# A change to a kernel

A Trainium2 kernel in raw Bass. Each change is traced through the code before it is run; then its result is given, and at the end why.

## The inputs

From the reference program:

~~~python
kernel_name = 'mk_prb_d1_jaxref_r4_4ffff2'
~~~

The reference program's inputs, by name, type and shape:

~~~text
L0_attn_x: float32 [16, 512, 256]
L0_attn_log_lambda: float32 [64]
L0_attn_B_w: float32 [64, 256]
L0_attn_C_w: float32 [256, 64]
L0_attn_D_skip: float32 [256]
L0_attn_ssm_norm_w: float32 [256]
L0_attn_ffn_norm_w: float32 [256]
L0_attn_w1: float32 [688, 256]
L0_attn_w2: float32 [256, 688]
L0_attn_w3: float32 [688, 256]
L0_ffn_gate_w: float32 [32, 256]
L0_ffn_gate_bias: float32 [32]
L0_ffn_w_gate: float32 [32, 128, 256]
L0_ffn_w_up: float32 [32, 128, 256]
L0_ffn_w_down: float32 [32, 256, 128]
L0_ffn_sh_gate: float32 [256, 256]
L0_ffn_sh_up: float32 [256, 256]
L0_ffn_sh_down: float32 [256, 256]
~~~

## The kernel

This version passes the check below. Parts that the changes do not touch are left out, as marked.

~~~python
from contextlib import ExitStack
import concourse.bass as bass
from concourse import mybir
P = 128
F32 = mybir.dt.float32
BF16 = mybir.dt.bfloat16
U32 = mybir.dt.uint32
ALU = mybir.AluOpType
ACT = mybir.ActivationFunctionType
AX_X = mybir.AxisListType.X
ds = bass.ds
D = 256
DC = D // P
N_STATE = 64
D_FF = 688
FT = -(-D_FF // P)
E = 32
NG = 8
EG = E // NG
TOP_GROUPS = 4
K = 8
INNER = 128
SHARED = 256
ROUTE_SCALE = 2.5
LN_EPS = 1e-5
RMS_EPS = 1e-6
WEXP = 3 * D
ROW = D + E
GT = 4
G = GT * P
class Steps:
    def __init__(self, eng, sem):
        self.eng, self.sem, self.n = eng, sem, 0
    def done(self, ins):
        ins.then_inc(self.sem, 1)
        self.n += 1
    def wait(self):
        self.eng.wait_ge(self.sem, self.n)
def build(nc, x, log_lambda, BT, CT, D_skip, ssm_w, ssm_w_col, ffn_w_col, w13T, w2T, gateT, gate_bias, wexp,
          shguT, shdT, out):
    T = x.shape[0]
    NT = T // P
    GROUPS = T // G
    HALVES = 2
    HT = NT // HALVES
    HW = HT * E
    NTILE = HT * K + E
    PAIRS = NTILE // 2
    ALL = HALVES * PAIRS
    NSLOT = NTILE * P
    SPAN = NSLOT + E * P
    TE_C = -(-NTILE // P)
    RING = 4
    CH = FT + SHARED // P
    HALF = CH // 2
    FIRST = 9
    LATE = range(FIRST, GROUPS)
    QUARTER = HT // 4
    assert GROUPS == 16 and NT == 64 and CH == 8 and NTILE % 2 == 0
    sorted_rows = [nc.dram_tensor(f"sorted_rows{h_}", [SPAN, ROW], F32).ap() for h_ in range(HALVES)]
    results = [nc.dram_tensor(f"results{h_}", [NSLOT, D], F32).ap() for h_ in range(HALVES)]
    parts = nc.dram_tensor("parts", [T, D], F32).ap()
    te_dram = nc.dram_tensor("te_dram", [HALVES, 2, P * TE_C], U32).ap()
    with ExitStack() as ctx:
        def sb(name, shape, dt=F32):
            return ctx.enter_context(nc.sbuf_tensor(name, shape, dt))
        def sem(name):
            return ctx.enter_context(nc.semaphore(name))
        def sems(name, n):
            return [sem(f"{name}{j}") for j in range(n)]
        big = sb("big", [P, E * WEXP])
        AT_X = 11264
        AT_ROWS = AT_X + 4 * GT * D
        assert AT_ROWS + HT * ROW == E * WEXP
        xr = [big[:, AT_X + j * GT * D:AT_X + (j + 1) * GT * D].rearrange("p (t d) -> p t d", d=D) for j in range(4)]
        xe = sb("xe", [P, HT * ROW])
        rows_of = [big[:, AT_ROWS:].rearrange("p (t w) -> p t w", w=ROW), xe[:, :].rearrange("p (t w) -> p t w", w=ROW)]
        gathered_at = [xe[:, j * K * D:(j + 1) * K * D].rearrange("p (k d) -> p k d", d=D) for j in range(RING)]
        part_tile = [xe[:, (RING * K + j) * D:(RING * K + j + 1) * D] for j in range(RING)]
        w13 = sb("w13", [P, 2, DC, D_FF])
        w2 = sb("w2", [P, FT, D])
        shgu = sb("shgu", [P, 2, DC, SHARED])
        shd = sb("shd", [P, SHARED // P, D])
        bT = sb("bT", [P, DC, N_STATE])
        cT = sb("cT", [N_STATE, D])
        gT = sb("gT", [P, DC, E])
        skip_w = sb("skip_w", [P, D])
        ssmw_col = sb("ssmw_col", [P, DC])
# ... lines 89 to 94 left out
        before = sb("before", [P, P], BF16)
# ... lines 96 to 98 left out
        rms_eps = sb("rms_eps", [P, 1])
        slots = sb("slots", [P, NT, K], U32)
        te_row = sb("te_row", [1, 2 * HALVES * NTILE], U32)
        te_u = sb("te_u", [P, 2, TE_C], U32)
        bn6 = sb("bn6", [P, 2, GT, 6])
        mv = sb("mv", [P, NT, 2])
        rstd = sb("rstd", [P, NT])
        nmr = sb("nmr", [P, NT])
        rinv = sb("rinv", [P, NT])
        ssz = sb("ssz", [P, GT])
        rz = sb("rz", [P, GT])
        at = [0]
        def scratch(n):
            at[0] += n
            assert at[0] <= AT_X
            return big[:, at[0] - n:at[0]]
        logits = scratch(NT * E)
        scores = scratch(NT * E)
        sc, work, sel, table, wt = (scratch(HW) for _ in range(5))
        masked, slot_t, repl = table, table, work
# ... lines 119 to 136 left out
        def te(a):
            return a.rearrange("p (t e) -> p t e", e=E)
        def scores_of(h):
            return te(scores)[:, h * HT:(h + 1) * HT, :]
        ARENA = 9472
        arena = sb("arena", [P, ARENA])
        at[0] = 0
        def take(n):
            at[0] += n
            assert at[0] <= ARENA
            return arena[:, at[0] - n:at[0]]
# ... lines 148 to 154 left out
        HR = 3
# ... lines 156 to 173 left out
        ps = ctx.enter_context(nc.psum_tensor("ps", [P, 8, 512], F32))
# ... lines 175 to 206 left out
        te_ready = sem("te_ready")
        te_stored = sems("te_stored", HALVES)
        te_loaded = sem("te_loaded")
        xn_ready = sem("xn_ready")
# ... lines 211 to 217 left out
        x1_ready = sem("x1_ready")
        x_used = sem("x_used")
        rms_z_ready = sem("rms_z_ready")
        z_ready = sem("z_ready")
# ... lines 222 to 226 left out
        down_done = sem("down_done")
        part_ready = sem("part_ready")
        part_stored = sems("part_stored", 2)
        scattered = [sems(f"scattered{h_}_", 4) for h_ in range(HALVES)]
        wexp_loaded = sem("wexp_loaded")
        rows_loaded = sems("rows_loaded", RING)
        rposed = sem("rposed")
        rT_ready = sem("rT_ready")
        wgu_ready = sem("wgu_ready")
        egu_ready = sem("egu_ready")
        eg_ready = sem("eg_ready")
        eh_ready = sem("eh_ready")
        ey_ready = sem("ey_ready")
        ey_act = sem("ey_act")
        ey_dve = sem("ey_dve")
        ey_stored = sems("ey_stored", RING)
        gathered = sems("gathered", RING)
        part_loaded = sems("part_loaded", RING)
        summed = sem("summed")
        out_stored = sems("out_stored", RING)
        block = ctx.enter_context(nc.Block())
        CONSTS = 13
        WEXP_LOADS = 1 + 1 + 4
        def f_rows(s):
            return P if s < CH - 1 else D_FF - (FT - 1) * P
        def group_rows(t, g):
            return t[g * G:(g + 1) * G, :].rearrange("(t p) d -> p t d", p=P)
        def xn_of(g):
            if g in LATE:
                return xn_late
            return rows_of[g // 8][:, g % 8 * GT:(g % 8 + 1) * GT, 0:D]
        def x_of(g):
            return xr[g % 4]
        def part_of(g):
            return part_late[g % 3] if g in LATE else part_early[g % 2]
        def pair_rows(of_halves, n):
            at_row = n % PAIRS * 2 * P
            return of_halves[n // PAIRS][at_row:at_row + 2 * P, :].rearrange("(s p) w -> p s w", p=P)
        def combine_after(n):
            return [i for i in range(HT) if PAIRS + 6 + i * 13 // 3 == n]
        def results_stored(eng, pairs):
            for q in range(RING):
                eng.wait_ge(ey_stored[q], 16 * len(range(q, pairs, RING)))
        def scattered_all(eng, half):
            for j in range(4):
                eng.wait_ge(scattered[half][j], 16 * K * QUARTER)
        @block.sync
        def _(sp):
            def load_x(n, g):
                sp.dma_start(xr[n % 4], group_rows(x, g)).then_inc(x_loaded[n % 4], 16)
            def load_x_a0(n):
                if n >= 4:
                    sp.wait_ge(a0_xn_dve, n - 3)
                    sp.wait_ge(a0_xn_act, n - 3)
                load_x(n, n % GROUPS)
            for n in range(8):
                load_x_a0(n)
            for dst, src in ((bT[:, :, :], BT), (ssmw_col[:, :], ssm_w_col),
# ... lines 285 to 293 left out
                sp.dma_start(dst, src).then_inc(consts_loaded, 16)
            for n in range(8, GROUPS + 4):
                load_x_a0(n)
            sp.wait_ge(routing_consts_made, 1)
            for half in range(HALVES):
                sp.dma_start(sorted_rows[half][HT * K * P:NSLOT, :]
                             .rearrange("(t p) w -> p t w", p=P),
                             pad_row.unsqueeze(1).to_broadcast([P, E, ROW])).then_inc(padded[half], 16)
            def store_padding(half, es):
                sp.wait_ge(starts_ready, half + 1)
                sp.wait_ge(padded[half], 16)
                for e in es:
                    start = sp.value_load(pad_starts[half][0:1, e:e + 1], min_val=0, max_val=SPAN - P)
                    sp.dma_start(sorted_rows[half][ds(start, P), :], pad_row).then_inc(padded[half], 16)
            def turn_tile_experts(half):
                sp.wait_ge(te_ready, half + 1)
                sp.dma_start(te_dram[half].rearrange("k (p c) -> p k c", c=TE_C), te_u[:, :, :]
                             ).then_inc(te_stored[half], 16)
                sp.wait_ge(te_stored[half], 16)
                for k in range(2):
                    at_row = (k * HALVES + half) * NTILE
                    sp.dma_start(te_row[:, at_row:at_row + NTILE], te_dram[half, k:k + 1, 0:NTILE]
                                 ).then_inc(te_loaded, 16)
            def load_wexp(lo, hi):
                sp.dma_start(big[:, lo:hi], wexp[:, lo:hi]).then_inc(wexp_loaded, 16)
            def store_part(g):
                sp.wait_ge(part_ready, g + 1)
                sp.dma_start(group_rows(parts, g), part_of(g)).then_inc(part_stored[g % 2], 16)
            store_padding(0, range(E // 2))
            for g in range(FIRST - 1):
                if g + 4 < FIRST:
                    sp.wait_ge(x_used, g + 1)
                    load_x(g + 4, g + 4)
                store_part(g)
                if g == 1:
# ... lines 329 to 333 left out
                if g == 5:
# ... lines 335 to 338 left out
                    load_wexp(0, AT_X)
            sp.wait_ge(x_used, FIRST)
            load_wexp(AT_X, AT_ROWS)
            sp.wait_ge(xposed, FIRST)
            for j in range(4):
                sp.wait_ge(scattered[0][j], 16 * K * QUARTER)
                load_wexp(AT_ROWS + j * QUARTER * ROW, AT_ROWS + (j + 1) * QUARTER * ROW)
            store_part(FIRST - 1)
            def load_rows(n):
                sp.dma_start(rows[n % RING], pair_rows(sorted_rows, n)).then_inc(rows_loaded[n % RING], 16)
            def load_part(i):
                if i >= RING:
                    sp.wait_ge(summed, i - RING + 1)
                sp.dma_start(part_tile[i % RING], parts[i * P:(i + 1) * P, :]).then_inc(part_loaded[i % RING], 16)
            def store_out(i):
                sp.wait_ge(summed, i + 1)
                sp.dma_start(out[i * P:(i + 1) * P, :], gathered_at[i % RING][:, 0, :]).then_inc(out_stored[i % RING], 16)
            sp.wait_ge(zposed, FIRST)
            sp.wait_ge(gu_ready, CH * (FIRST - 1) + 2)
            sp.wait_ge(rms_z_ready, FIRST)
            for n in range(RING):
                load_rows(n)
            for par in range(2):
                sp.wait_ge(part_stored[par], 16 * len(range(par, FIRST, 2)))
            for n in range(ALL):
                sp.wait_ge(ey_act, n + 1)
                sp.wait_ge(ey_dve, n + 1)
                sp.dma_start(pair_rows(results, n), ey[n % RING]).then_inc(ey_stored[n % RING], 16)
                if n + RING == PAIRS:
                    scattered_all(sp, 1)
                if n + RING < ALL:
                    load_rows(n + RING)
                for i in combine_after(n + 6):
                    load_part(i)
                for i in combine_after(n - 2):
                    store_out(i)
            assert not combine_after(ALL - 2) and not combine_after(ALL - 1)
            sp.wait_ge(wgu_ready, ALL)
            for g in range(FIRST, FIRST + 4):
                load_x(g, g)
            for i in range(HT, HT + GT):
                load_part(i)
            for g in LATE:
                for t in range(GT):
                    store_out((g - 1) * GT + t)
                    if t == 2 and g + 4 < GROUPS:
                        sp.wait_ge(x_used, g + 1)
                        load_x(g + 4, g + 4)
            for t in range(GT):
                store_out((GROUPS - 1) * GT + t)
            for q in range(RING):
                sp.wait_ge(out_stored[q], 16 * (NT // RING))
        @block.gpsimd
        def _(pool):
            step = Steps(pool, pool_step)
            step.done(nc.gpsimd.memset(ident[:, :], 0.0))
            step.done(nc.gpsimd.memset(before[:, :], 1.0))
            nc.gpsimd.memset(ones_bf[:, :], 1.0)
            nc.gpsimd.memset(zeros_bf[:, :], 0.0)
            nc.gpsimd.memset(ln_eps[:, :], LN_EPS)
            nc.gpsimd.memset(rms_eps[:, :], RMS_EPS)
            step.wait()
            nc.gpsimd.affine_select(out=ident[:, :], in_=ident[:, :], compare_op=ALU.not_equal, fill=1.0, base=0,
                                    pattern=[[-1, P]], channel_multiplier=1)
            nc.gpsimd.affine_select(out=before[:, :], in_=before[:, :], compare_op=ALU.is_gt, fill=0.0, base=0,
                                    pattern=[[1, P]], channel_multiplier=-1).then_inc(consts_made, 1)
            nc.gpsimd.memset(pad_row, 0.0)
            step.done(nc.gpsimd.memset(restart_et, 1.0))
            nc.gpsimd.iota(tile_u, pattern=[[1, TE_C]], base=0, channel_multiplier=TE_C)
            nc.gpsimd.iota(unused_u, pattern=[[1, E]], base=NTILE, channel_multiplier=0)
            step.wait()
            nc.gpsimd.memset(restart_et.rearrange("p (e t) -> p e t", t=HT)[:, :, 0:1], 0.0
                             ).then_inc(routing_consts_made, 1)
            pool.wait_ge(starts_ready, 1)
            pool.wait_ge(padded[0], 16)
            for e in range(E // 2, E):
                start = pool.value_load(pad_starts[0][0:1, e:e + 1], min_val=0, max_val=SPAN - P)
                pool.dma_start(sorted_rows[0][ds(start, P), :], pad_row).then_inc(padded_by_pool, 16)
            pool.wait_ge(padded_by_pool, 16 * (E // 2))
            pool.wait_ge(padded[0], 16 * (E // 2 + 1))
            for half in range(HALVES):
                if half:
                    pool.wait_ge(padded[1], 16 * (E + 1))
                pool.wait_ge(routing_done, half + 1)
                for t in range(HT):
                    for k in range(K):
                        pool.indirect_dma_start(
                            out=sorted_rows[half],
                            out_offset=bass.IndirectOffsetOnAxis(ap=slots[:, half * HT + t, k:k + 1], axis=0),
                            in_=rows_of[half][:, t, :], in_offset=None).then_inc(scattered[half][t // QUARTER], 16)
            scattered_all(pool, 1)
            for half in range(HALVES):
                results_stored(pool, PAIRS * (half + 1))
                for i in range(half * HT, (half + 1) * HT):
                    if i >= RING:
                        pool.wait_ge(out_stored[i % RING], 16 * (i // RING))
                    for k in range(K):
                        pool.indirect_dma_start(
                            out=gathered_at[i % RING][:, k, :], out_offset=None, in_=results[half],
                            in_offset=bass.IndirectOffsetOnAxis(ap=slots[:, i, k:k + 1], axis=0)
                        ).then_inc(gathered[i % RING], 16)
        @block.scalar
        def _(act):
            step = Steps(act, act_step)
            act.dma_start(gT[:, :, :], gateT).then_inc(router_loaded, 16)
            act.wait_ge(consts_made, 1)
            def a0_std(g):
                act.wait_ge(var_ready, g + 1)
                nc.scalar.activation(rstd[:, g * GT:(g + 1) * GT], mv[:, g * GT:(g + 1) * GT, 1], ACT.Sqrt,
                                     bias=ln_eps[:, :]).then_inc(std_ready, 1)
            def a0_normalise(g):
                act.wait_ge(nmr_ready, g + 1)
                for t in range(GT // 2, GT):
                    i = g * GT + t
                    last = nc.scalar.activation(xn_a0(g)[:, t, :], xr[g % 4][:, t, :],
                                                ACT.Identity, bias=nmr[:, i:i + 1], scale=rstd[:, i:i + 1])
                last.then_inc(a0_xn_act, 1)
            def xn_a0(g):
                return rows_of[g // 8][:, g % 8 * GT:(g % 8 + 1) * GT, 0:D]
            def a0_copy(g):
                act.wait_ge(a0_xposed, g + 1)
                for c in range(DC):
                    last = nc.scalar.activation(a0_xT[g % 2][:, c, :], ps[:, 2 * (g % 2) + c, :], ACT.Copy)
                last.then_inc(a0_xT_ready, 1)
            def a0_copy_products(g):
                act.wait_ge(a0_products_ready, g + 1)
                nc.scalar.activation(a0_lT[g % 2], ps[0:E, 4 + g % 2, :], ACT.Copy).then_inc(a0_lT_ready, 1)
            def a0_keep_logits(g):
                act.wait_ge(a0_logits_ready, g + 1)
                nc.scalar.activation(logits[:, g * GT * E:(g + 1) * GT * E], ps[:, 6 + g % 2, 0:GT * E], ACT.Copy
                                     ).then_inc(logits_kept, 1)
            for g in range(-3, GROUPS):
                if 0 <= g + 2 < GROUPS:
                    a0_normalise(g + 2)
                if 0 <= g + 1 < GROUPS:
                    a0_copy(g + 1)
                if 0 <= g + 3 < GROUPS:
                    a0_std(g + 3)
                if g >= 0:
# ... lines 478 to 483 left out
            def xT_copy(n):
                act.wait_ge(xposed, n + 1)
                for c in range(DC):
                    last = nc.scalar.activation(xT[:, c, :], ps[:, c, :], ACT.Copy)
                last.then_inc(xT_ready, 1)
            def rms_z(n):
                act.wait_ge(x1_ready, n + 1)
                for t in range(GT):
                    last = nc.scalar.activation(z[:, t, :], x1[:, t, :], ACT.Square, accum_out=ssz[:, t:t + 1])
                step.done(last)
                step.wait()
                nc.scalar.activation(ssz[:, :], ssz[:, :], ACT.Sqrt, bias=rms_eps[:, :], scale=1.0 / D
                                     ).then_inc(rms_z_ready, 1)
            def zT_copy(n):
                act.wait_ge(zposed, n + 1)
                for c in range(DC):
                    last = nc.scalar.activation(zT[:, c, :], ps[:, c, :], ACT.Copy)
                last.then_inc(zT_ready, 1)
            def gate_tile(g, s):
                c = CH * g + s
                act.wait_ge(gu_ready, c + 1)
                if c >= 2:
                    act.wait_ge(h_made, c - 1)
                m = f_rows(s)
                nc.scalar.activation(gate[s % 2][0:m, :], ps[0:m, 2 + 2 * (s % 2), :], ACT.Silu
                                     ).then_inc(gate_ready, 1)
            def act_group(g, more):
                for s in range(CH):
                    gate_tile(g, s)
                    if more and s == 1:
                        xT_copy(g + 1)
                    if more and s == 5:
                        rms_z(g + 1)
                if more:
                    zT_copy(g + 1)
            xT_copy(0)
            act.wait_ge(consts_loaded, 16 * CONSTS)
            nc.scalar.activation(lam[:, :], loglam[:, :], ACT.Sigmoid).then_inc(lam_ready, 1)
            act.wait_ge(logits_kept, GROUPS)
            nc.scalar.activation(scores, logits, ACT.Sigmoid).then_inc(scores_ready, 1)
            rms_z(0)
# ... lines 525 to 528 left out
            def load_experts(n):
                act.load(regs[n // 2 % 3], te_row[0:1, HALVES * NTILE + 2 * n:HALVES * NTILE + 2 * n + 4])
            def rT_copy(n):
                act.wait_ge(rposed, n + 1)
                nc.scalar.activation(rT[n % 2], ps[:, n % 2, :], ACT.Copy).then_inc(rT_ready, 1)
            def e_gate(n):
                act.wait_ge(egu_ready, n + 1)
                nc.scalar.activation(
                    eg[n % 2], ps[:, 2 + n % 2, :].rearrange("p (s u i) -> p s u i", s=2, u=2)[:, :, 0, :], ACT.Silu
                ).then_inc(eg_ready, 1)
            def e_out(n):
                e = act.snap(regs[n // 2 % 3][2 * (n % 2)], min_val=0, max_val=E - 1)
                act.wait_ge(ey_ready, n + 1)
                if n >= RING:
                    act.wait_ge(ey_stored[n % RING], 16 * (n // RING))
                nc.scalar.activation(ey[n % RING][:, 0, :], ps[:, 4 + 2 * (n % 2), 0:D], ACT.Copy,
                                     scale=rows[n % RING][:, 0, ds(e + D, 1)]).then_inc(ey_act, 1)
            act.wait_ge(te_loaded, 16 * 2 * HALVES)
            for par in range(2):
                act.wait_ge(part_stored[par], 16 * len(range(par, FIRST, 2)))
            rT_copy(0)
            for n in range(ALL):
# ... lines 551 to 557 left out
            e_out(ALL - 1)
            act.wait_ge(ey_dve, ALL)
            xT_copy(FIRST)
            results_stored(act, ALL)
# ... lines 562 to 566 left out
        def _(dve):
            step = Steps(dve, dve_step)
            tt, tsc = nc.vector.tensor_tensor, nc.vector.tensor_scalar
            def do(ins):
                step.done(ins)
                step.wait()
            def a0_stats(g):
                dve.wait_ge(x_loaded[g % 4], 16 * (g // 4 + 1))
                for t in range(GT):
                    last = nc.vector.bn_stats(bn6[:, g % 2, t, :], xr[g % 4][:, t, :])
                do(last)
                for t in range(GT):
                    last = nc.vector.bn_aggr(mv[:, g * GT + t, :], bn6[:, g % 2, t, :])
                do(last)
                dve.sem_inc(var_ready, 1)
            def normalise(dst, src, g, tiles):
                for t in range(tiles):
                    i = g * GT + t
                    last = tsc(dst[:, t, :], src[:, t, :], rstd[:, i:i + 1], nmr[:, i:i + 1], ALU.mult, ALU.add)
                return last
            def a0_normalise(g):
                of_g = slice(g * GT, (g + 1) * GT)
                dve.wait_ge(std_ready, g + 1)
                do(nc.vector.reciprocal(rstd[:, of_g], rstd[:, of_g]))
                do(nc.vector.scalar_tensor_tensor(nmr[:, of_g], mv[:, of_g, 0], -1.0, rstd[:, of_g],
                                                  ALU.mult, ALU.mult))
                dve.sem_inc(nmr_ready, 1)
                normalise(rows_of[g // 8][:, g % 8 * GT:(g % 8 + 1) * GT, 0:D], xr[g % 4], g, GT // 2
                          ).then_inc(a0_xn_dve, 1)
# ... lines 596 to 600 left out
            def r_pairs(half):
                dve.wait_ge(scores_ready, 1)
                dve.wait_ge(routing_consts_made, 1)
                do(tt(te(sc), scores_of(half), bias_row[:, :].unsqueeze(1).to_broadcast([P, HT, E]), ALU.add))
                v = [sc.rearrange("p (n j) -> p n j", j=EG)[:, :, j] for j in range(EG)]
                tt(hi01, v[0], v[1], ALU.max)
                tt(lo01, v[0], v[1], ALU.min)
                tt(hi23, v[2], v[3], ALU.max)
                do(tt(lo23, v[2], v[3], ALU.min))
            def r_groups():
                tt(gs, hi01, hi23, ALU.max)
                do(tt(lo01, lo01, lo23, ALU.max))
                do(tt(hi01, hi01, hi23, ALU.min))
                do(tt(hi01, hi01, lo01, ALU.max))
                do(tt(gs, gs, hi01, ALU.add))
                for g in range(NG):
                    last = nc.vector.memset(rank_tg[:, :, g:g + 1], float(NG - 1 - g))
                do(last)
            def r_ranks(s):
                do(tt(beats_tg[:, :, 0:NG - s], gs_tg[:, :, 0:NG - s], gs_tg[:, :, s:NG], ALU.is_ge))
                do(tt(rank_tg[:, :, s:NG], rank_tg[:, :, s:NG], beats_tg[:, :, 0:NG - s], ALU.add))
                do(tt(rank_tg[:, :, 0:NG - s], rank_tg[:, :, 0:NG - s], beats_tg[:, :, 0:NG - s], ALU.subtract))
            def r_mask():
                do(tsc(beats, rank, float(TOP_GROUPS), None, ALU.is_lt))
                do(tt(masked.rearrange("p (n j) -> p n j", j=EG), sc.rearrange("p (n j) -> p n j", j=EG),
                      beats.unsqueeze(2).to_broadcast([P, HT * NG, EG]), ALU.mult))
            def r_top8(b):
                for j in range(8):
                    last = nc.vector.max(max8[:, b % 2, j, :], te(masked)[:, 8 * b + j, :])
                do(last)
                for j in range(8):
                    t = 8 * b + j
                    last = nc.vector.match_replace(te(repl)[:, t, :], max8[:, b % 2, j, :], te(masked)[:, t, :], -1e30)
                step.done(last)
            def r_select():
                step.wait()
                tt(sel_et.rearrange("p (e t) -> p t e", t=HT), te(repl), te(masked), ALU.not_equal
                   ).then_inc(sel_et_ready, 1)
                do(tt(sel, repl, masked, ALU.not_equal))
            def r_slots(half, b):
                r = slice(512 * b, 512 * (b + 1))
                counts, ranks = ps[:, 2 + 2 * b, :], ps[:, 3 + 2 * b, :]
                dve.wait_ge(ranks_ready, 2 * half + b + 1)
                do(nc.vector.tensor_tensor_scan(work[:, r], restart_et, counts, 0.0, ALU.mult, ALU.add))
                do(nc.vector.tensor_copy(ne[:, b * 512 // HT:(b + 1) * 512 // HT],
                                         work[:, r].rearrange("p (e t) -> p e t", t=HT)[:, :, HT - 1]))
                do(tt(work[:, r], work[:, r], counts, ALU.subtract))
                step.done(tt(work[:, r], work[:, r], ranks, ALU.add))
                step.wait()
                dve.sem_inc(ranks_used, 1)
            def r_bases(half):
# ... lines 652 to 666 left out
                do(tsc(base, base, float(P), 1.0, ALU.mult, ALU.add))
                tsc(pad_starts[half], full, float(P), None, ALU.mult).then_inc(starts_ready, 1)
            def r_slot_table(half):
                do(tt(te(slot_t).rearrange("p t e -> p e t"), work.rearrange("p (e t) -> p e t", t=HT),
                      base.unsqueeze(2).to_broadcast([P, E, HT]), ALU.add))
                do(tt(slot_t, slot_t, sel, ALU.mult))
                for t in range(HT):
                    last = nc.vector.max(top_slots[:, t * K:(t + 1) * K], te(slot_t)[:, t, :])
                do(last)
                step.done(tsc(slots[:, half * HT:(half + 1) * HT, :].rearrange("p t k -> p (t k)"), top_slots, -1.0,
                              None, ALU.add))
            def r_weights(half):
                do(tt(te(wt), scores_of(half), te(sel), ALU.mult))
                do(nc.vector.tensor_reduce(den, te(wt), AX_X, ALU.add))
                do(tsc(den, den, 1e-20, None, ALU.add))
                do(nc.vector.reciprocal(den, den))
                do(tsc(den, den, ROUTE_SCALE, None, ALU.mult))
                do(tt(rows_of[half][:, :, D:ROW], te(wt), den.unsqueeze(2).to_broadcast([P, HT, E]), ALU.mult))
                dve.sem_inc(routing_done, 1)
            def r_tile_experts(half):
                do(nc.vector.tensor_copy(tile_f, tile_u))
                do(tt(te_cmp, tile_f.unsqueeze(2).to_broadcast([P, TE_C, E]),
                      endt.unsqueeze(1).to_broadcast([P, TE_C, E]), ALU.is_ge))
                do(nc.vector.tensor_reduce(te_f, te_cmp, AX_X, ALU.add))
                do(tsc(te_f, te_f, float(E - 1), None, ALU.min))
                if half:
                    dve.wait_ge(te_stored[half - 1], 16)
                tsc(te_u[:, 0, :], te_f, float(WEXP), None, ALU.mult)
                do(nc.vector.tensor_copy(te_u[:, 1, :], te_f))
                dve.sem_inc(te_ready, 1)
# ... lines 697 to 711 left out
            def route(g, s):
                if g == 0:
                    r_choice(0, s)
                for half, after in ((0, 1), (1, 4)):
                    if g == after and s == 0:
                        r_slot_table(half)
                        r_weights(half)
                    if g == after and s == 1:
                        r_tile_experts(half)
                k = (CH * g + s - 12) // 2
                if 0 <= k < 8 and s % 2 == 0:
                    r_choice(1, k)
            def route_late(g):
                if g in (0, 3):
                    half = g // 3
                    r_slots(half, 0)
                    r_slots(half, 1)
                    r_bases(half)
            def a1_norm(g):
                if g in LATE:
                    dve.wait_ge(x_loaded[g % 4], 16 * ((GROUPS + g) // 4 + 1))
                    normalise(xn_late, x_of(g), g, GT).then_inc(xn_ready, 1)
            def bu_scale(n):
                dve.wait_ge(bu_ready, n + 1)
                tt(bu, ps[:, 0, 0:GT * N_STATE].rearrange("p (t n) -> p t n", n=N_STATE),
                   rinv[:, n * GT:(n + 1) * GT].unsqueeze(2).to_broadcast([P, GT, N_STATE]), ALU.mult
                   ).then_inc(bu_scaled, 1)
            def scan(n):
                dve.wait_ge(buT_ready, n + 1)
                nc.vector.tensor_tensor_scan(hs, lam_b[:, :], ps[0:N_STATE, 1, :], 0.0, ALU.mult, ALU.add
                                             ).then_inc(hs_ready, 1)
            def make_x1(n):
                for t in range(GT):
                    last = nc.vector.scalar_tensor_tensor(z[:, t, :], xn_of(n)[:, t, :],
                                                          rinv[:, n * GT + t:n * GT + t + 1],
                                                          skip_w[:, :], ALU.mult, ALU.mult)
                do(last)
                do(tt(z, z, xn_of(n), ALU.add))
                dve.wait_ge(y_ready, n + 1)
                for b in range(2):
                    last = tt(x1[:, 2 * b:2 * b + 2, :], z[:, 2 * b:2 * b + 2, :],
                              ps[:, b, :].rearrange("p (t d) -> p t d", d=D), ALU.add)
                last.then_inc(x1_ready, 1)
                dve.wait_ge(x1_ready, n + 1)
                dve.wait_ge(x_loaded[n % 4], 16 * ((GROUPS + n) // 4 + 1))
                if 2 <= n < FIRST:
                    dve.wait_ge(part_stored[n % 2], 16 * (n // 2))
                tt(part_of(n), x_of(n), x1, ALU.add).then_inc(x_used, 1)
            def make_z(n):
                dve.wait_ge(rms_z_ready, n + 1)
                do(nc.vector.reciprocal(rz[:, :], ssz[:, :]))
                for t in range(GT):
                    last = tsc(z[:, t, :], x1[:, t, :], rz[:, t:t + 1], None, ALU.mult)
                last.then_inc(z_ready, 1)
            def h_tile(g, s):
                c = CH * g + s
                m = f_rows(s)
                dve.wait_ge(gate_ready, c + 1)
                if c >= HR:
                    dve.wait_ge(down_done, c - HR + 1)
                tt(h[c % HR][0:m, :], gate[s % 2][0:m, :], ps[0:m, 3 + 2 * (s % 2), :], ALU.mult).then_inc(h_made, 1)
            def finish_part(g):
                dve.wait_ge(down_done, CH * (g + 1))
                for b in range(2):
                    last = tt(part_of(g)[:, 2 * b:2 * b + 2, :], part_of(g)[:, 2 * b:2 * b + 2, :],
                              ps[:, 6 + b, :].rearrange("p (t d) -> p t d", d=D), ALU.add)
                step.done(last)
                step.wait()
                dve.sem_inc(part_ready, 1)
            def combine(i):
                y = gathered_at[i % RING]
                dve.wait_ge(gathered[i % RING], 16 * K * (i // RING + 1))
                do(tt(y[:, 0:4, :], y[:, 0:4, :], y[:, 4:8, :], ALU.add))
                do(tt(y[:, 0:2, :], y[:, 0:2, :], y[:, 2:4, :], ALU.add))
                do(tt(y[:, 0, :], y[:, 0, :], y[:, 1, :], ALU.add))
                if i // GT in LATE:
                    rest = part_of(i // GT)[:, i % GT, :]
                else:
                    dve.wait_ge(part_loaded[i % RING], 16 * (i // RING + 1))
                    rest = part_tile[i % RING]
                tt(y[:, 0, :], y[:, 0, :], rest, ALU.add).then_inc(summed, 1)
            def dve_group(g, more):
                if more:
                    a1_norm(g + 1)
                for s in range(CH):
                    h_tile(g, s)
                    if g < FIRST:
                        route(g, s)
                    elif s % 2 == 1:
                        combine((g - 1) * GT + s // 2)
                    if more and s == 2:
                        bu_scale(g + 1)
                    if more and s == 3:
                        scan(g + 1)
                    if more and s == 4:
                        make_x1(g + 1)
                    if more and s == 6:
                        make_z(g + 1)
                finish_part(g)
                if g < FIRST:
                    route_late(g)
            do(tt(rinv[:, :], mv[:, :, 1], rstd[:, :], ALU.mult))
            tt(rinv[:, :], rinv[:, :], rstd[:, :], ALU.mult).then_inc(ms_x_ready, 1)
            dve.wait_ge(consts_loaded, 16 * CONSTS)
            for c in range(DC):
                last = tsc(bT[:, c, :], bT[:, c, :], ssmw_col[:, c:c + 1], None, ALU.mult)
            last.then_inc(bT_folded, 1)
            do(nc.vector.memset(lam_b[:, :], 1.0))
# ... lines 820 to 823 left out
            dve.wait_ge(lam_ready, 1)
            do(tsc(lam_b[:, :], lam_b[:, :], lam[:, :], None, ALU.mult))
            scan(0)
            for c in range(DC):
                for m in range(2):
                    last = tsc(w13[:, m, c, :], w13[:, m, c, :], ffnw_col[:, c:c + 1], None, ALU.mult)
            last.then_inc(w13_folded, 1)
            make_x1(0)
# ... lines 832 to 836 left out
            def load_tables(n):
                dve.load(offsets[n // 2 % 3], te_row[0:1, 2 * n:2 * n + 4])
                dve.load(experts[n // 2 % 3], te_row[0:1, HALVES * NTILE + 2 * n:HALVES * NTILE + 2 * n + 4])
            def copy_weights(n):
                if n >= 2:
                    dve.wait_ge(egu_ready, n - 1)
                for s in range(2):
                    at_w = dve.snap(offsets[n // 2 % 3][2 * (n % 2) + s], min_val=0, max_val=(E - 1) * WEXP)
                    last = nc.vector.tensor_copy(wgu[n % 2][:, s, :], big[:, ds(at_w, 4 * INNER)])
                last.then_inc(wgu_ready, 1)
            def e_hidden(n):
                dve.wait_ge(eg_ready, n + 1)
                if n >= 2:
                    dve.wait_ge(ey_ready, n - 1)
                tt(eh[n % 2], eg[n % 2], ps[:, 2 + n % 2, :].rearrange("p (s u i) -> p s u i", s=2, u=2)[:, :, 1, :],
                   ALU.mult).then_inc(eh_ready, 1)
            def e_out(n):
                e = dve.snap(experts[n // 2 % 3][2 * (n % 2) + 1], min_val=0, max_val=E - 1)
                dve.wait_ge(ey_ready, n + 1)
                if n >= RING:
                    dve.wait_ge(ey_stored[n % RING], 16 * (n // RING))
                tsc(ey[n % RING][:, 1, :], ps[:, 5 + 2 * (n % 2), 0:D], rows[n % RING][:, 1, ds(e + D, 1)], None,
                    ALU.mult).then_inc(ey_dve, 1)
            dve.wait_ge(te_loaded, 16 * 2 * HALVES)
            dve.wait_ge(wexp_loaded, 16 * WEXP_LOADS)
            for par in range(2):
                dve.wait_ge(part_stored[par], 16 * len(range(par, FIRST, 2)))
            load_tables(0)
            copy_weights(0)
            for n in range(ALL):
                if n + 1 < ALL:
                    if n % 2 == 1:
                        load_tables(n + 1)
                    copy_weights(n + 1)
                e_hidden(n)
                if n >= 1:
                    e_out(n - 1)
                for i in combine_after(n):
                    combine(i)
            e_out(ALL - 1)
            dve.wait_ge(ey_act, ALL)
            a1_norm(FIRST)
            bu_scale(FIRST)
            scan(FIRST)
            make_x1(FIRST)
            make_z(FIRST)
            results_stored(dve, ALL)
            for g in LATE:
                dve_group(g, g + 1 < GROUPS)
            for t in range(GT):
                combine((GROUPS - 1) * GT + t)
        @block.tensor
        def _(pe):
            mm, tp = nc.tensor.matmul, nc.tensor.transpose
            def a0_transpose(g):
                pe.wait_ge(a0_xn_dve, g + 1)
                pe.wait_ge(a0_xn_act, g + 1)
                src = rows_of[g // 8][:, g % 8 * GT:(g % 8 + 1) * GT, 0:D]
                for c in range(DC):
                    for t in range(GT):
                        last = tp(ps[:, 2 * (g % 2) + c, t * P:(t + 1) * P], src[:, t, c * P:(c + 1) * P], ident[:, :])
                last.then_inc(a0_xposed, 1)
            def a0_router(g):
                pe.wait_ge(a0_xT_ready, g + 1)
                for c in range(DC):
                    last = mm(ps[0:E, 4 + g % 2, :], gT[:, c, :], a0_xT[g % 2][:, c, :], start=c == 0, stop=c == DC - 1)
                last.then_inc(a0_products_ready, 1)
            def a0_logits(g):
                pe.wait_ge(a0_lT_ready, g + 1)
                if g >= 2:
                    pe.wait_ge(logits_kept, g - 1)
                for t in range(GT):
                    last = tp(ps[:, 6 + g % 2, t * E:(t + 1) * E], a0_lT[g % 2][:, t * P:(t + 1) * P], ident[0:E, 0:E])
                last.then_inc(a0_logits_ready, 1)
            pe.wait_ge(consts_made, 1)
            pe.wait_ge(router_loaded, 16)
            a0_transpose(0)
            for g in range(GROUPS):
                if g + 1 < GROUPS:
                    a0_transpose(g + 1)
                a0_router(g)
                if g >= 1:
                    a0_logits(g - 1)
            a0_logits(GROUPS - 1)
            def rank_product(half, b):
                cols = sel_et[:, 512 * b:512 * (b + 1)]
                mm(ps[:, 2 + 2 * b, :], ones_bf[:, :], cols, start=True, stop=True)
                mm(ps[:, 3 + 2 * b, :], before[:, :], cols, start=True, stop=True).then_inc(ranks_ready, 1)
            def transpose_group(src, posed):
                for c in range(DC):
                    for t in range(GT):
                        last = tp(ps[:, c, t * P:(t + 1) * P], src[:, t, c * P:(c + 1) * P], ident[:, :])
                last.then_inc(posed, 1)
            def transpose_x(n):
                if n in LATE:
                    pe.wait_ge(xn_ready, n - FIRST + 1)
                transpose_group(xn_of(n), xposed)
            def transpose_z(n):
                pe.wait_ge(z_ready, n + 1)
                transpose_group(z, zposed)
            def bu_product(n):
                pe.wait_ge(xT_ready, n + 1)
                for t in range(GT):
                    for c in range(DC):
                        last = mm(ps[:, 0, t * N_STATE:(t + 1) * N_STATE], xT[:, c, t * P:(t + 1) * P],
                                  bT[:, c, :], start=c == 0, stop=c == DC - 1)
                last.then_inc(bu_ready, 1)
            def bu_transpose(n):
                pe.wait_ge(bu_scaled, n + 1)
                for t in range(GT):
                    last = tp(ps[0:N_STATE, 1, t * P:(t + 1) * P], bu[:, t, :], ident[:, :])
                last.then_inc(buT_ready, 1)
            def y_product(n):
                pe.wait_ge(hs_ready, n + 1)
                for t in range(GT):
                    last = mm(ps[:, t // 2, (t % 2) * D:(t % 2 + 1) * D], hs[:, t * P:(t + 1) * P], cT[:, :],
                              start=True, stop=True)
                last.then_inc(y_ready, 1)
# ... lines 955 to 967 left out
            def down_product(g, s):
                c = CH * g + s
                pe.wait_ge(h_made, c + 1)
                if s == 0:
                    if g > 0:
                        pe.wait_ge(part_ready, g)
                    for b in range(2):
                        mm(ps[:, 6 + b, :], zeros_bf[:, :],
# ... lines 976 to 982 left out
            def pe_group(g, more):
# ... lines 984 to 1003 left out
                if g in (0, 3):
# ... lines 1005 to 1007 left out
                    rank_product(g // 3, 1)
            pe.wait_ge(a0_xT_ready, GROUPS)
            transpose_x(0)
            pe.wait_ge(bT_folded, 1)
# ... lines 1012 to 1016 left out
            transpose_z(0)
            pe.wait_ge(logits_kept, GROUPS)
            for g in range(FIRST):
                pe_group(g, g + 1 < FIRST)
            regs = [[pe.alloc_register(f"offset{j}_{k}") for k in range(4)] for j in range(3)]
            def load_offsets(n):
                pe.load(regs[n // 2 % 3], te_row[0:1, 2 * n:2 * n + 4])
            def r_transpose(n):
                pe.wait_ge(rows_loaded[n % RING], 16 * (n // RING + 1))
                for s in range(2):
                    for c in range(DC):
                        j = 2 * s + c
                        last = tp(ps[:, n % 2, j * P:(j + 1) * P], rows[n % RING][:, s, c * P:(c + 1) * P], ident[:, :])
                last.then_inc(rposed, 1)
# ... lines 1031 to 1042 left out
            def e_down(n):
                if n >= 2:
                    pe.wait_ge(ey_act, n - 1)
                    pe.wait_ge(ey_dve, n - 1)
                pe.wait_ge(eh_ready, n + 1)
                for s in range(2):
                    at_w = pe.snap(regs[n // 2 % 3][2 * (n % 2) + s], min_val=0, max_val=(E - 1) * WEXP)
                    last = mm(ps[:, 4 + 2 * (n % 2) + s, 0:D], eh[n % 2][:, s, :], big[:, ds(at_w + 2 * D, D)],
                              start=True, stop=True)
                last.then_inc(ey_ready, 1)
            pe.wait_ge(te_loaded, 16 * 2 * HALVES)
            pe.wait_ge(zT_ready, FIRST)
            pe.wait_ge(part_ready, FIRST)
            r_transpose(0)
            pe.wait_ge(wexp_loaded, 16 * WEXP_LOADS)
# ... lines 1058 to 1070 left out
            transpose_z(FIRST)
            pe.wait_ge(ey_act, ALL)
            pe.wait_ge(ey_dve, ALL)
            for g in LATE:
                pe_group(g, g + 1 < GROUPS)
def kernel(**inputs):
# ... lines 1077 to 1080 left out
    def split(m):
        return m.reshape(-1, P, m.shape[1]).transpose(1, 0, 2)
# ... lines 1083 to 1104 left out
    args = [nc.dram_tensor(k, v.shape, mybir.dt.from_np(v.dtype), kind="ExternalInput").ap()
            for k, v in arrays.items()]
    out = nc.dram_tensor("out", arrays["in_x"].shape, F32, kind="ExternalOutput").ap()
# ... lines 1108 to 1111 left out
~~~

## The check

Each version is built for the chip and then run in the instruction-level simulator with its race detector on. The run must end, and the outputs must be finite and agree with the reference within bounds. A version can fail by a data race, a semaphore race, a deadlock, NaN or inf, wrong values, a read of memory that it has not written, or a refusal by the build. The simulator fills memory that was never written with NaN and refuses most reads of bytes that still belong to an earlier tile. The race detector takes semaphore waits and drains, with what follows from them, as order. Queue order serves between TensorE's matmuls and transposes, except in the row-tile case below; on another engine it does not order a compute instruction's write after an earlier compute instruction's read, whatever the distance. It also counts as data races, when nothing orders them, two engines on one PSUM bank and 32-partition quadrant, reads included; two matmuls from different row tiles of one tiling mode into one bank and quadrant; and two Pool instructions in which different Q7 cores both read or both write the same 16 partitions, the cores being counted from each operand's start partition. A wait on an engine's compute instruction covers its earlier compute instructions. Most reads of SBUF or PSUM bytes last written under another tensor's name are refused, padding included.

## Change 1, to the kernel above

~~~diff
--- before.py
+++ after.py
@@ -75,8 +75,7 @@
         xr = [big[:, AT_X + j * GT * D:AT_X + (j + 1) * GT * D].rearrange("p (t d) -> p t d", d=D) for j in range(4)]
         xe = sb("xe", [P, HT * ROW])
         rows_of = [big[:, AT_ROWS:].rearrange("p (t w) -> p t w", w=ROW), xe[:, :].rearrange("p (t w) -> p t w", w=ROW)]
-        gathered_at = [xe[:, j * K * D:(j + 1) * K * D].rearrange("p (k d) -> p k d", d=D) for j in range(RING)]
-        part_tile = [xe[:, (RING * K + j) * D:(RING * K + j + 1) * D] for j in range(RING)]
+        acc = [xe[:, j * GT * D:(j + 1) * GT * D].rearrange("p (t d) -> p t d", d=D) for j in range(RING)]
         w13 = sb("w13", [P, 2, DC, D_FF])
         w2 = sb("w2", [P, FT, D])
         shgu = sb("shgu", [P, 2, DC, SHARED])
@@ -240,9 +239,8 @@
         ey_act = sem("ey_act")
         ey_dve = sem("ey_dve")
         ey_stored = sems("ey_stored", RING)
-        gathered = sems("gathered", RING)
+        gathered = [sems(f"gathered{j}_", GT) for j in range(RING)]
         part_loaded = sems("part_loaded", RING)
-        summed = sem("summed")
         out_stored = sems("out_stored", RING)
         block = ctx.enter_context(nc.Block())
         CONSTS = 13
@@ -262,8 +260,9 @@
         def pair_rows(of_halves, n):
             at_row = n % PAIRS * 2 * P
             return of_halves[n // PAIRS][at_row:at_row + 2 * P, :].rearrange("(s p) w -> p s w", p=P)
-        def combine_after(n):
-            return [i for i in range(HT) if PAIRS + 6 + i * 13 // 3 == n]
+        def sums_gathered(eng, g, k):
+            for t in range(GT):
+                eng.wait_ge(gathered[g % RING][t], 16 * (K * (g // RING) + k))
         def results_stored(eng, pairs):
             for q in range(RING):
                 eng.wait_ge(ey_stored[q], 16 * len(range(q, pairs, RING)))
@@ -346,13 +345,12 @@
             store_part(FIRST - 1)
             def load_rows(n):
                 sp.dma_start(rows[n % RING], pair_rows(sorted_rows, n)).then_inc(rows_loaded[n % RING], 16)
-            def load_part(i):
-                if i >= RING:
-                    sp.wait_ge(summed, i - RING + 1)
-                sp.dma_start(part_tile[i % RING], parts[i * P:(i + 1) * P, :]).then_inc(part_loaded[i % RING], 16)
-            def store_out(i):
-                sp.wait_ge(summed, i + 1)
-                sp.dma_start(out[i * P:(i + 1) * P, :], gathered_at[i % RING][:, 0, :]).then_inc(out_stored[i % RING], 16)
+            def store_out(g):
+                if g < FIRST:
+                    sums_gathered(sp, g, K)
+                else:
+                    sp.wait_ge(part_ready, g + 1)
+                sp.dma_start(group_rows(out, g), acc[g % RING]).then_inc(out_stored[g % RING], 16)
             sp.wait_ge(zposed, FIRST)
             sp.wait_ge(gu_ready, CH * (FIRST - 1) + 2)
             sp.wait_ge(rms_z_ready, FIRST)
@@ -368,26 +366,17 @@
                     scattered_all(sp, 1)
                 if n + RING < ALL:
                     load_rows(n + RING)
-                for i in combine_after(n + 6):
-                    load_part(i)
-                for i in combine_after(n - 2):
-                    store_out(i)
-            assert not combine_after(ALL - 2) and not combine_after(ALL - 1)
             sp.wait_ge(wgu_ready, ALL)
             for g in range(FIRST, FIRST + 4):
                 load_x(g, g)
-            for i in range(HT, HT + GT):
-                load_part(i)
             for g in LATE:
-                for t in range(GT):
-                    store_out((g - 1) * GT + t)
-                    if t == 2 and g + 4 < GROUPS:
-                        sp.wait_ge(x_used, g + 1)
-                        load_x(g + 4, g + 4)
-            for t in range(GT):
-                store_out((GROUPS - 1) * GT + t)
-            for q in range(RING):
-                sp.wait_ge(out_stored[q], 16 * (NT // RING))
+                if g + 4 < GROUPS:
+                    sp.wait_ge(x_used, g + 1)
+                    load_x(g + 4, g + 4)
+                store_out(g - 1)
+            store_out(GROUPS - 1)
+            for j in range(RING):
+                sp.wait_ge(out_stored[j], 16 * (GROUPS // RING))
         @block.gpsimd
         def _(pool):
             step = Steps(pool, pool_step)
@@ -427,16 +416,43 @@
                             out_offset=bass.IndirectOffsetOnAxis(ap=slots[:, half * HT + t, k:k + 1], axis=0),
                             in_=rows_of[half][:, t, :], in_offset=None).then_inc(scattered[half][t // QUARTER], 16)
             scattered_all(pool, 1)
-            for half in range(HALVES):
-                results_stored(pool, PAIRS * (half + 1))
-                for i in range(half * HT, (half + 1) * HT):
-                    if i >= RING:
-                        pool.wait_ge(out_stored[i % RING], 16 * (i // RING))
-                    for k in range(K):
+            def load_part(g):
+                if g >= RING:
+                    pool.wait_ge(out_stored[g % RING], 16 * (g // RING))
+                pool.dma_start(acc[g % RING], group_rows(parts, g)).then_inc(part_loaded[g % RING], 16)
+            def gather_sums(g):
+                if g < FIRST:
+                    pool.wait_ge(part_loaded[g % RING], 16 * (g // RING + 1))
+                else:
+                    pool.wait_ge(out_stored[g % RING], 16 * (g // RING))
+                for k in range(K):
+                    for t in range(GT):
+                        if k:
+                            pool.wait_ge(gathered[g % RING][t], 16 * (K * (g // RING) + k))
                         pool.indirect_dma_start(
-                            out=gathered_at[i % RING][:, k, :], out_offset=None, in_=results[half],
-                            in_offset=bass.IndirectOffsetOnAxis(ap=slots[:, i, k:k + 1], axis=0)
-                        ).then_inc(gathered[i % RING], 16)
+                            out=acc[g % RING][:, t, :], out_offset=None, in_=results[g // (GROUPS // HALVES)],
+                            in_offset=bass.IndirectOffsetOnAxis(ap=slots[:, g * GT + t, k:k + 1], axis=0),
+                            compute_op=ALU.add if k or g < FIRST else ALU.bypass
+                        ).then_inc(gathered[g % RING][t], 16)
+            def store_sums(g):
+                sums_gathered(pool, g, K)
+                pool.dma_start(group_rows(out, g), acc[g % RING]).then_inc(out_stored[g % RING], 16)
+            for par in range(2):
+                pool.wait_ge(part_stored[par], 16 * len(range(par, FIRST, 2)))
+            for g in range(RING):
+                load_part(g)
+            results_stored(pool, PAIRS)
+            for g in range(FIRST - 1):
+                gather_sums(g)
+                if g >= 1:
+                    store_sums(g - 1)
+                if g >= 2 and g + 2 < FIRST:
+                    load_part(g + 2)
+            store_sums(FIRST - 2)
+            load_part(FIRST - 1)
+            results_stored(pool, ALL)
+            for g in range(FIRST - 1, GROUPS):
+                gather_sums(g)
         @block.scalar
         def _(act):
             step = Steps(act, act_step)
@@ -771,25 +787,17 @@
                     dve.wait_ge(down_done, c - HR + 1)
                 tt(h[c % HR][0:m, :], gate[s % 2][0:m, :], ps[0:m, 3 + 2 * (s % 2), :], ALU.mult).then_inc(h_made, 1)
             def finish_part(g):
+                whole = acc[g % RING] if g in LATE else part_of(g)
                 dve.wait_ge(down_done, CH * (g + 1))
                 for b in range(2):
-                    last = tt(part_of(g)[:, 2 * b:2 * b + 2, :], part_of(g)[:, 2 * b:2 * b + 2, :],
+                    last = tt(whole[:, 2 * b:2 * b + 2, :], whole[:, 2 * b:2 * b + 2, :],
                               ps[:, 6 + b, :].rearrange("p (t d) -> p t d", d=D), ALU.add)
                 step.done(last)
                 step.wait()
                 dve.sem_inc(part_ready, 1)
-            def combine(i):
-                y = gathered_at[i % RING]
-                dve.wait_ge(gathered[i % RING], 16 * K * (i // RING + 1))
-                do(tt(y[:, 0:4, :], y[:, 0:4, :], y[:, 4:8, :], ALU.add))
-                do(tt(y[:, 0:2, :], y[:, 0:2, :], y[:, 2:4, :], ALU.add))
-                do(tt(y[:, 0, :], y[:, 0, :], y[:, 1, :], ALU.add))
-                if i // GT in LATE:
-                    rest = part_of(i // GT)[:, i % GT, :]
-                else:
-                    dve.wait_ge(part_loaded[i % RING], 16 * (i // RING + 1))
-                    rest = part_tile[i % RING]
-                tt(y[:, 0, :], y[:, 0, :], rest, ALU.add).then_inc(summed, 1)
+            def add_sums(g):
+                sums_gathered(dve, g, K)
+                do(tt(acc[g % RING], acc[g % RING], part_of(g), ALU.add))
             def dve_group(g, more):
                 if more:
                     a1_norm(g + 1)
@@ -797,8 +805,6 @@
                     h_tile(g, s)
                     if g < FIRST:
                         route(g, s)
-                    elif s % 2 == 1:
-                        combine((g - 1) * GT + s // 2)
                     if more and s == 2:
                         bu_scale(g + 1)
                     if more and s == 3:
@@ -807,6 +813,8 @@
                         make_x1(g + 1)
                     if more and s == 6:
                         make_z(g + 1)
+                if g in LATE:
+                    add_sums(g)
                 finish_part(g)
                 if g < FIRST:
                     route_late(g)
@@ -871,8 +879,6 @@
                 e_hidden(n)
                 if n >= 1:
                     e_out(n - 1)
-                for i in combine_after(n):
-                    combine(i)
             e_out(ALL - 1)
             dve.wait_ge(ey_act, ALL)
             a1_norm(FIRST)
@@ -880,11 +886,8 @@
             scan(FIRST)
             make_x1(FIRST)
             make_z(FIRST)
-            results_stored(dve, ALL)
             for g in LATE:
                 dve_group(g, g + 1 < GROUPS)
-            for t in range(GT):
-                combine((GROUPS - 1) * GT + t)
         @block.tensor
         def _(pe):
             mm, tp = nc.tensor.matmul, nc.tensor.transpose
~~~

### Trace

1. The diff, in order.
- `gathered_at` and `part_tile` become `acc[0..3]`, each 1024 floats, in `xe[:, 0:4096]`.
- `gathered` becomes 4×4 semaphores, and `summed` goes.
- `combine_after` goes and `sums_gathered` appears.
- SP: `load_part` goes, `store_out` is per group, and the expert loop loses its combine traffic.
- Pool: plain part loads, chained accumulating gathers, and stores of groups 0..7.
- DVE: `finish_part` adds into `acc` for late groups, `add_sums` is new, and `combine` and `results_stored(dve, ALL)` go.

2. Space in `xe`. HT = 32 and ROW = 288 give 9216 floats. The old views used 8192 + 1024 = 9216; the new ones use 4096. No other view is newly overlapped. Semaphores grow by 12 and shrink by 1; the full total is not printed, but growth is small.

3. Are the old bytes in `xe` free when Pool first loads parts? `rows_of[1]` is read by the half-1 scatters, which `scattered_all(pool, 1)` covers. It is also read by `xn_of(8)`, since LATE starts at 9. Pool waits `part_stored[0]` ≥ 80 and `part_stored[1]` ≥ 64, so group 8 is stored, hence `part_ready` ≥ 9. DVE raised that after `make_x1(8)` and after waiting `down_done` ≥ 72, and PE's transposes of group 8 precede those matmuls. The same waits order the reads of `parts` behind its writes. All readers of the old contents are finished.

4. The gather chain, `gather_sums(0)`.
- It waits `part_loaded[0]` ≥ 16, then k=0 adds onto the loaded part.
- k=1 waits `gathered[0][t]` ≥ 16, and k=7 waits ≥ 112.
- One DMA per (slot, t) semaphore is in flight, so full multiples of 16 mean landed data. The Trainium skill warns that an accumulating DMA beside another access of the same bytes loses updates; here each k waits for the previous one.
- The operation is fp32 accumulate issued from Pool, the side where the Trainium skill places accumulation. Each destination is named once.
- Group 5 starts at 16·8 = 128, reached before `store_sums(1)` was issued.

Within one group the chain holds.

5. Source data. Groups 0..7 use `results[0]` after `results_stored(pool, PAIRS)` with PAIRS = 144. Groups 8..15 use `results[1]` after the wait for ALL = 288. Each `ey_stored[q]` has one store in flight, because `e_out` waits before reusing its slot. The reads follow the writes.

6. The part loads by hand.
- Before the loop: `load_part(0..3)`.
- The loop is `for g in range(FIRST - 1)`, g = 0..7, with `if g >= 2 and g + 2 < FIRST: load_part(g + 2)`.
- g=2 loads 4, waiting `out_stored[0]` ≥ 16, which `store_sums(0)` supplies from g=1.
- g=3 loads 5, g=4 loads 6, g=5 loads 7.
- g=6: 8 < 9 holds, so it loads 8, waiting `out_stored[0]` ≥ 32. `store_sums(4)` was issued at g=5.
- g=7: 9 < 9 fails.

After the loop come `store_sums(FIRST - 2)`, group 7, and then `load_part(FIRST - 1)`, which is group 8 again. Group 8 is therefore loaded twice into `acc[0]`, both times incrementing `part_loaded[0]`.

7. Does anything order the two loads of group 8? The second waits only `out_stored[0]` ≥ 32, already met by the first load's own wait. Between them Pool runs `store_sums(6)` if not earlier (issued at g=7), `gather_sums(7)` and `store_sums(7)`. More exactly, g=6 runs `gather_sums(6)`, `store_sums(5)`, load 8; then g=7 runs `gather_sums(7)`, `store_sums(6)`; then `store_sums(7)`. Their waits are on `part_loaded[3]`, `gathered[3]` and `gathered[2]`. Only `gather_sums` waits on `part_loaded`, and the last wait on `part_loaded[0]` was for group 4, at 32. No wait on `part_loaded[0]` reaches the first load's increment. The Trainium skill states that DMAs through one engine or queue are not ordered in their writes and that only the completion semaphore orders them. Two writes of `acc[0]` therefore have no wait on `part_loaded[0]` between them.

8. What follows at `gather_sums(8)`. It waits `part_loaded[0]` ≥ 16·(8//4 + 1) = 48. Group 0 gives 16, group 4 gives 32, the first load of group 8 gives 48 and the second gives 64. The wait can pass on the first load alone, while the second still writes. The accumulating gathers of k=0 are then unordered with that plain write. `results_stored(pool, ALL)` lies between and makes the second load finish long before in time, but it gives no dependency on it. So there is a data race on `acc[0]`.

9. Late groups.
- `gather_sums(9)` waits `out_stored[1]` ≥ 32, from groups 1 and 5.
- k=0 uses bypass, overwriting the old sums. `add_sums(9)` waits `gathered[1][t]` ≥ 16·(16+8) = 384, and `finish_part` adds PSUM banks 6 and 7.
- SP stores at `part_ready` ≥ 10.
- `gather_sums(12)` waits `out_stored[0]` ≥ 48, from SP's `store_out(8)`, which waits `gathered[0][t]` ≥ 384.
- `gather_sums(15)` waits `out_stored[3]` ≥ 48, from group 11.

No cycle appears. SP's `x_used` ≥ g+1 comes from `make_x1(g)`, which DVE runs before `add_sums(g)`. SP finally waits 64 per slot, matching four stores each.

10. The removed `results_stored(dve, ALL)`. The first new overwrite in the late loop is `h_tile(9, 0)`, which waits `gate_ready`. ACT has its own printed `results_stored(act, ALL)`, though its later group calls are left out. `a1_norm(10)` writes `xn_late`, already written by `a1_norm(9)` before the old wait. The printed lines show no fault here.

11. Weighing. The duplicate load of group 8 is fixed by the loop bounds and occurs on every schedule. The first conflict met is at the second `load_part(8)`, a write of `acc[0]` unordered with the first load's write. The wait for 48 comes later in Pool's program. Values would probably be right, since both loads carry the same bytes. The forecast is a data race on `acc[0]`, with a semaphore race on `part_loaded[0]` as the rival report.

Verdict before the run: it fails with a data race (chance of passing: 4 in 100).

### Result

The version failed with a data race.

~~~text
RaceCondition: Single-core race (core 0)
READ(xe) without proper synchronization with prior op WRITE(xe) that updates part_loaded0 to 64, but this READ only waited on part_loaded0 >= 48. Both are SDMA packets (numbered per (queue, engine) ring, over the whole run, in the order their producers registered them): prior is packets on SWDGE queue 0 (qPoolDynamic) engines 0,1,2,3,4,5,6,7,8,9,10,11,12,13,14,15 (#801 on engine 0); current is packets on SWDGE queue 0 (qPoolDynamic) engines 0,1,2,3,4,5,6,7,8,9,10,11,12,13,14,15 (#802 on engine 0): same ring (engine 0), but no packet from #801 up to (not including) #802 carries DMB, and a bit o [cut]
Prior Instruction I-4896 :  PL DMACopy wait:S[out_stored0]>=32 out=[dt.float32@xe_set:[[9216, 128], [256, 4], [1, 256]]] in=[dt.float32@parts_set+1048576:[[256, 128], [32768, 4], [1, 256]]] queue=qPoolDynamic mode=Copy oob_is_err=True cce_op=AluOpType.bypass single_packet=False ant_dge_precooked=False  update:S[part_loaded0]+=16
Current Instruction I-4904 :  PL DMACopy out=[dt.float32@xe_set:[[9216, 128], [1, 256]]] in=[dt.float32@results1_set:[[256, 36864], [1, 256]], dt.uint32@slots_set+256:[[512, 128], [1, 1]], R[Pool_last_index_4902]] queue=qPoolDynamic mode=Copy oob_is_err=True cce_op=AluOpType.add single_packet=False ant_dge_precooked=False  update:S[gathered0_0]+=16
~~~

## Trying a fix

Step 8 found this fault. Prior I-4896 is the second load of group 8, raising part_loaded0 to 64. Current I-4904 is the first k=0 accumulating gather of group 8, covered only by >= 48. The line `load_part(FIRST - 1)` after the loop is surplus; the message is cut after "a bit o".

~~~diff
--- before.py
+++ after.py
@@ -450,5 +450,4 @@
                     load_part(g + 2)
             store_sums(FIRST - 2)
-            load_part(FIRST - 1)
             results_stored(pool, ALL)
             for g in range(FIRST - 1, GROUPS):
~~~

Group 8 keeps the load issued at g=6, so part_loaded[0] ends at exactly 48 and the wait in gather_sums(8) covers every write of the part. Its slot is free through out_stored[0] >= 32. Slots 1 to 3 never had a third load. No count or space grows. The remaining risk is a hidden fault in the late groups, such as one behind the removed results_stored(dve, ALL); their printed waits recount cleanly, so it weighs little. Chance of passing: 88 in 100.

The patched version stopped with an error in the simulator.

~~~text
RuntimeError: Attempt to update semaphore #207 out_stored0 but it's being used by a software dma
~~~

### A second try, on top of the first

The first fault is gone: the race on part_loaded0 is not reported, and a second fault that it hid now shows. The message says that out_stored0 is updated while a software DMA uses it. Pool's `store_sums` raises out_stored[0] for groups 0 and 4 through the software queue; SP's `store_out(8)` raises the same semaphore from a hardware queue. Change 1 split the output stores so. The same mixing stands on slots 1 to 3, with groups 9, 10 and 11. The kernel keeps `padded` and `padded_by_pool` apart in this way. A repair needs one semaphore set per kind of queue, with every wait recounted: groups 4 to 11 follow Pool's stores, groups 12 to 15 follow SP's. Moving all stores to one engine would also serve, but would alter the order of its waits.

~~~diff
--- before.py
+++ after.py
@@ -243,4 +243,5 @@
         part_loaded = sems("part_loaded", RING)
         out_stored = sems("out_stored", RING)
+        sums_stored = sems("sums_stored", RING)
         block = ctx.enter_context(nc.Block())
         CONSTS = 13
@@ -377,5 +378,6 @@
             store_out(GROUPS - 1)
             for j in range(RING):
-                sp.wait_ge(out_stored[j], 16 * (GROUPS // RING))
+                sp.wait_ge(sums_stored[j], 16 * ((FIRST - 1) // RING))
+                sp.wait_ge(out_stored[j], 16 * ((GROUPS - FIRST + 1) // RING))
         @block.gpsimd
         def _(pool):
@@ -419,11 +421,13 @@
             def load_part(g):
                 if g >= RING:
-                    pool.wait_ge(out_stored[g % RING], 16 * (g // RING))
+                    pool.wait_ge(sums_stored[g % RING], 16 * (g // RING))
                 pool.dma_start(acc[g % RING], group_rows(parts, g)).then_inc(part_loaded[g % RING], 16)
             def gather_sums(g):
                 if g < FIRST:
                     pool.wait_ge(part_loaded[g % RING], 16 * (g // RING + 1))
+                elif g < FIRST - 1 + RING:
+                    pool.wait_ge(sums_stored[g % RING], 16 * (g // RING))
                 else:
-                    pool.wait_ge(out_stored[g % RING], 16 * (g // RING))
+                    pool.wait_ge(out_stored[g % RING], 16 * ((g - FIRST + 1) // RING))
                 for k in range(K):
                     for t in range(GT):
@@ -437,5 +441,5 @@
             def store_sums(g):
                 sums_gathered(pool, g, K)
-                pool.dma_start(group_rows(out, g), acc[g % RING]).then_inc(out_stored[g % RING], 16)
+                pool.dma_start(group_rows(out, g), acc[g % RING]).then_inc(sums_stored[g % RING], 16)
             for par in range(2):
                 pool.wait_ge(part_stored[par], 16 * len(range(par, FIRST, 2)))
~~~

Each set now has one issuing engine. Pool gives 32 per slot; groups 9 to 11 wait for that. Groups 12 to 15 wait for out_stored of 16, raised by SP's stores of groups 8 to 11. SP's last waits ask 32 of each set, so all sixteen stores are covered. Four semaphores are added; number 207 for out_stored0 leaves room below 256. A fault in the late groups could still be hidden, since the stop came at the first SP store. Chance of passing: 85 in 100.

The patched version passed the check.

The run confirms both repairs together: `part_loaded[0]` ends at 48, and each store semaphore has one issuing engine. The patch removes the race and the sharing that the simulator refuses; it was not run on a chip. It adds no order beyond what change 1 intended and gives up only four semaphores. The printed code shows no further place to mend. The `sums_stored` hunks were tested only together, so no single one is proven necessary.

## Why change 1 failed

A wait on a load's semaphore shows that load's completion only at a count that no other load can fill, and a shared ring does not order a read after an earlier write. The Trainium skill's page "DMA: Bandwidth & Descriptors" gives both. Change 1 loaded group 8 in the loop and again after it, so the second load raised `part_loaded[0]` to 64 while the gathers of group 8 were covered only by the wait for 48. Before the change, SP issued one part load for each tile of groups 0 to 8 and `combine` waited for that load's own count.

The second fault is of another kind. The simulator refuses an update of a semaphore that a software DMA is using, and change 1 let Pool's software stores and SP's hardware stores raise the same four. Before the change, SP alone stored outputs, so `out_stored` had one kind of issuer. The order between the stores and the waits was sound in both versions; only the sharing had to go. The message shows a refusal by the simulator; whether the sharing would do harm on a chip is not shown.

On a chip nothing orders the pair either. The skill page says a plain write landing between an accumulate's read and write is lost, and a late load would erase sums already added. `results_stored(pool, ALL)` may delay the gather and make this rare; that was not run.

The trace in hindsight. The trace forecast the data race rightly, and steps 6 to 8 decided it.

Step 11 is false in "The first conflict met is at the second `load_part(8)`": the message reports the gather's read against that load's write, the pair of step 8, and no write against write. The checker did not object to the two loads by themselves: the second was issued before the gather and drew no report. No separate semaphore race on `part_loaded[0]` was reported. The reason that step 11 gives for "Values would probably be right" also fails: both loads carry the same bytes, but the second one, landing after a gather, would put the bare part back over the sums.

Step 9 counted the waits on `out_stored` but did not remark that Pool and SP both raise it. The run of the first try showed that this alone stops the version, so the trace missed a second fault. Step 10 leaned partly on left-out ACT lines; the patched version passed without `results_stored(dve, ALL)`.

To carry over. When loads are prefetched inside a loop and finished after it, list every index each call site issues, and check that each consumer's wait counts every load of its slot that was issued before it. When stores move to a second engine, also list which engines raise each semaphore, and give software and hardware DMAs separate ones.
